# A change to a kernel

A Trainium2 kernel in raw Bass. Each change is traced through the code before it is run; then its result is given, and at the end why.

## The inputs

From the reference program:

~~~python
kernel_name = 'mk_cond_resid_d2_seqx_r4_52c477'
_drawn_inputs = setup_inputs
def setup_inputs(seed: int=0):
    np.random.seed(seed)
    _w = jnp.asarray
    def _rec_inputs():
        import jax
        import jax.numpy as jnp
        _rk = jax.random.key(seed)
        x = -0.000125 + 0.9999 * jax.random.normal(jax.random.fold_in(_rk, 1), (8, 256, 1024), jnp.float32)
        _lenS = 256 - jax.random.randint(jax.random.fold_in(_rk, 7), (8,), 0, max(1, 256 // 4) + 1, jnp.int32)
        _lenS2 = 256 - jax.random.randint(jax.random.fold_in(_rk, 8), (8,), 0, max(1, 256 // 4) + 1, jnp.int32)
        itok_B_0_7 = jax.random.randint(jax.random.fold_in(_rk, 11), (8,), 0, 8, jnp.int32)
        itok_B_0_15 = jax.random.randint(jax.random.fold_in(_rk, 12), (8,), 0, 16, jnp.int32)
        return (x, itok_B_0_7, itok_B_0_15)
    x, itok_B_0_7, itok_B_0_15 = _rec_inputs()
    def _L0_cond_setup():
        import jax, jax.numpy as jnp
        import numpy as np
        TOP_K = 2
        LANG_BIAS = 5.0
        SCALING = 32.0 / 16.0
        LANGUAGE_PAD_ID = -1
        key = jax.random.key(seed)
        ks = jax.random.split(key, 6)
        B, T, D, O, E, R = (4, 512, 1024, 1024, 8, 16)
        x = jax.random.normal(ks[0], (B, T, D), dtype=jnp.float32)
        language_ids = jax.random.randint(ks[1], (B,), 0, E).astype(jnp.int64)
        W = jax.random.normal(ks[2], (O, D), dtype=jnp.float32) * (1.0 / np.sqrt(D))
        Wr = jax.random.normal(ks[3], (E, D), dtype=jnp.float32) * (1.0 / np.sqrt(D))
        A = jax.random.normal(ks[4], (E, R, D), dtype=jnp.float32) * (1.0 / np.sqrt(D))
        Bm = jax.random.normal(ks[5], (O, R), dtype=jnp.float32) * 0.0
        Bm = jnp.broadcast_to(Bm, (E, O, R)) + jax.random.normal(ks[5], (E, O, R), dtype=jnp.float32) * 0.02
        return {'x': x, 'language_ids': language_ids, 'W': W, 'Wr': Wr, 'A': A, 'B': Bm}
    _L0_cond_all = _L0_cond_setup()
    _L0_cond_in = {k: v for k, v in _L0_cond_all.items() if k in ('W', 'Wr', 'A', 'B')}
    del _L0_cond_all
    def _L1_cond_setup():
        import jax, jax.numpy as jnp
        import numpy as np
        MAX_LORAS = 16
        IN, OUT = (1024, 1024)
        B, S = (8, 512)
        key = jax.random.key(seed)
        k1, k2, k3 = jax.random.split(key, 3)
        x = jax.random.normal(k1, (B, S, IN), dtype=jnp.float32)
        adapter_ids = jax.random.randint(k2, (B,), 0, MAX_LORAS)
        weight = jax.random.normal(k3, (MAX_LORAS, OUT, IN), dtype=jnp.float32) * 0.02
        return {'x': x, 'adapter_ids': adapter_ids, 'weight': weight}
    _L1_cond_all = _L1_cond_setup()
    _L1_cond_in = {k: v for k, v in _L1_cond_all.items() if k in ('weight',)}
    del _L1_cond_all
    return {'x': x, 'itok_B_0_7': itok_B_0_7, 'itok_B_0_15': itok_B_0_15, 'L0_cond_W': _L0_cond_in['W'], 'L0_cond_Wr': _L0_cond_in['Wr'], 'L0_cond_A': _L0_cond_in['A'], 'L0_cond_B': _L0_cond_in['B'], 'L1_cond_weight': _L1_cond_in['weight']}
def setup_inputs(seed=0):
    import zlib
    import numpy as np
    out = dict(_drawn_inputs(seed))
    spreads = {}
    factors = {'L0_cond_Wr': 4.977}
    for name, (base, spread) in spreads.items():
        noise = np.random.default_rng([zlib.crc32(name.encode()), seed]).standard_normal(out[name].shape)
        drawn = base * np.exp(spread * noise) if base else spread * noise
        out[name] = jnp.asarray(drawn.astype(out[name].dtype))
    for name, factor in factors.items():
        out[name] = (out[name] * factor).astype(out[name].dtype)
    return out
~~~

## The kernel

This version passes the check below. Parts that the changes do not touch are left out, as marked.

~~~python
import concourse.bass as bass
from concourse import mybir
from contextlib import ExitStack
def cond_resid_kernel(nc, x, lang_ids, adapter_ids, w0, wr, a, b, w1, out):
    F32 = mybir.dt.float32
    F32R = mybir.dt.float32r
    I32 = mybir.dt.int32
    U32 = mybir.dt.uint32
    ALU = mybir.AluOpType
    ACT = mybir.ActivationFunctionType
    NB, T, D = x.shape
    E, R, _ = a.shape
    NA = w1.shape[0]
    P = 128
    Q = 4
    S = P // Q
    DQ = D // Q
    M = D // P
    HM = M // 2
    HALF = 512
    XT = HALF // P
    TT = T // P
    SPANS = NB * T // (2 * HALF)
    ER = E * R
    FC = ER + E
# ... lines 26 to 33 stand in the diff
    QUARTERS = ("11", "22", "21", "12")
    ADDED = ("11", "22", "12")
    def product_end(s, i, r=HM - 1):
        first = 16 * (7 * s + AT[i])
# ... lines 38 to 40 left out
    def x_item(s, h, t):
        return ("x", s, h, t)
    GROUPS = 3
    NW1 = NB * M
    L1_OUTS = NB * 2 * TT
    OUTS = 4
    KEPT = 4
    RAW = 3
# ... lines 49 to 56 stand in the diff
    for n in range(NW1):
        SLOT["w1", n] = (N_LOADS + n) % RAW if n < EARLY else (n - EARLY + RAW) % RAW1
    ALL_LOADS = LOADS + [("w1", n) for n in range(NW1)]
    TURN_AT = {item: k for k, item in enumerate(ALL_LOADS)}
    FILLS, BEFORE = {}, {}
    for s in range(RAW1):
# ... lines 63 to 69 stand in the diff
    for i in (5, 4, 3):
        PIECES += [("bd",)] if i == 4 else []
        PIECES += [("u", i, r) for r in range(HM)] + [("x", 0, i, k) for k in range(HM)]
    for i in ORDER:
        PIECES += [("x", 1, i, k) for k in range(HM)]
    PIECE_AT = {p: k for k, p in enumerate(PIECES)}
# ... lines 76 to 83 left out
    UNIT_AT = {u: n for n, u in enumerate(UNITS)}
    x_rows = x.rearrange("n t d -> (n t) d")
    out_rows = out.rearrange("n t d -> (n t) d")
    a_rows = a.rearrange("e r d -> (e r) d")
    w1_rows = w1.rearrange("n o i -> (n o) i")
    b_pairs = b.rearrange("(c e) (s k) r -> c s e (k r)", c=Q, s=S)
    x1_kept = nc.dram_tensor("x1_kept", [NB, P, M, T], F32, kind="Internal").ap()
    ctx = ExitStack()
    with ctx:
        def sb(name, shape, dt=F32):
            return ctx.enter_context(nc.sbuf_tensor(name, shape, dt))
        def sem(name):
            return ctx.enter_context(nc.semaphore(name))
        OP = HM * HALF
        W_SHAPE, X_SHAPE, RING_SHAPE = [P, 10 * OP], [P, M, D], [P, RING, HALF]
        with nc.sbuf_tensor("weights_f32", W_SHAPE, F32) as weights_f, \
                nc.sbuf_tensor("turned_w_f32", X_SHAPE, F32) as turned_wf, \
                nc.sbuf_tensor("tokens_f32", X_SHAPE, F32) as tokens_f, \
                nc.sbuf_tensor("ring_f32", RING_SHAPE, F32) as ring_f:
# ... lines 103 to 107 left out
        bT_hi, bT_lo = sb("bT_hi", [ER, D], F32R), sb("bT_lo", [ER, D], F32R)
        bd_hi, bd_lo = sb("bd_hi", [ER, HALF], F32R), sb("bd_lo", [ER, HALF], F32R)
        gT_hi, gT_lo = sb("gT_hi", [ER, 2, HALF], F32R), sb("gT_lo", [ER, 2, HALF], F32R)
        fac = sb("fac", [P, M, ER + S])
        raw = sb("raw", [P, RAW, D])
        stage = sb("stage", [P, 2, D])
        ident = sb("ident", [P, P])
# ... lines 115 to 120 left out
        GT = 2 * XT
# ... lines 122 to 130 left out
        banks = ctx.enter_context(nc.psum_tensor("banks", [P, 8, HALF], F32))
# ... lines 132 to 134 left out
        def u_whole(i, low):
            at = op_at(f"{i}{'hl'[low]}")
            return weights[:, at:at + OP].rearrange("p (r f) -> p r f", r=HM)
        def quarter_w(i, r, of=turned_wf):
# ... lines 139 to 143 left out
        early_hi = weights[:, op_at("7h"):op_at("7h") + 2 * OP].rearrange("p (m f) -> p m f", m=M)
        early_lo = weights[:, op_at("6h"):op_at("6h") + 2 * OP].rearrange("p (m f) -> p m f", m=M)
# ... lines 146 to 150 left out
        def quarter_x(h, m, of=tokens_f):
            return of[:, h * XT:(h + 1) * XT, m * P:(m + 1) * P]
        def half_x(h, t, last):
            return tokens_f[:, h * XT + t, last * HALF:(last + 1) * HALF]
# ... lines 155 to 157 left out
        def unit(s, i, k, low, of=ring):
            return of[:, UNIT_AT[s, i, k, low] % RING].rearrange("p (t f) -> p t f", t=XT)
        def x_part(s, i, k, low):
            if s == 0 and i in (1, 2):
                return (early_lo if low else early_hi)[:, (HM if i == 2 else 0) + k].rearrange("p (t f) -> p t f", t=XT)
            if low and i in (7, 5, 4, 3):
                return own_place(i, k, tokens)
            return unit(s, i, k, low)
# ... lines 166 to 171 stand in the diff
                t = p[1]
                cut = slice(t * P, (t + 1) * P)
                return (tokens_f[:, t].rearrange("p (m f) -> p m f", m=M), early_hi[:, :, cut], early_lo[:, :, cut])
            if kind == "wt":
                r = p[1]
                pairs = weights[:, 0:4 * OP].rearrange("p (i l r f) -> p i l r f", i=2, l=2, r=HM)
                return (turned_wf[:, r].rearrange("p (i f) -> p i f", i=2), pairs[:, :, 0, r], pairs[:, :, 1, r])
            if kind == "b":
                return b_turned, bT_hi[:], bT_lo[:]
            if kind == "bd":
                return bd_sum, bd_hi[:], bd_lo[:]
            if kind == "u":
                _, i, r = p
                return s2_sum(r) if i == 6 else quarter_w(i, r), u_part(i, r, 0), u_part(i, r, 1)
            _, s, i, k = p
# ... lines 187 to 190 left out
            src = unit(s, i, k, 1, ring_f) if i == 6 else own_place(i, k, tokens_f)
            return src, x_part(s, i, k, 0), x_part(s, i, k, 1)
        def main_bank(s, r):
            return banks[:, (4 * s + r) % 8, :]
        def side_bank(s, r):
            return banks[:, (4 * s + 4 + r) % 8, :]
        def feature_bank(s, h, t):
            return (0 if s else 4) + 2 * h + t // 2
        def features_of(s, h):
            at = feature_bank(s, h, 0)
            return banks[:, at:at + 2, 0:2 * FC]
        def gT_ps(s):
            at = 0 if s else 4
            return banks[:, at:at + 2, :]
        def kept_slot(e):
            return stage[:].rearrange("p a (b f) -> p (a b) f", b=2)[:, e % KEPT]
        wr_raw = sums2[:, 0, 0:2 * P]
        spare = stage[:].rearrange("p s f -> p (s f)")
        h_all = spare[:, 0:GT * FC].rearrange("p (j f) -> p j f", j=GT)
        def scratch(k):
            at = GT * FC + k * GT * E
# ... lines 212 to 217 stand in the diff
        wr_zeroed = sem("wr_zeroed")
        consts = sem("consts")
        ones_added = sem("ones_added")
        transposed = sem("transposed")
        fac_done = sem("fac_done")
        setup = sem("setup")
        t1_done = sem("t1_done")
        t2_done = sem("t2_done")
# ... lines 226 to 232 left out
        hi_done = sem("hi_done")
        lo_done = sem("lo_done")
        steps = sem("steps")
        featured = sem("featured")
# ... lines 237 to 264 left out
        def featured_at(s, h, t):
            return GT * s + XT * h + t
        def w1_part(g, low):
            if g % GROUPS == 2:
                return turned_w[:, HM * low:HM * (low + 1)].rearrange("p s (m f) -> p (s m) f", m=2)
            at = 4 * OP * (g % GROUPS) + 2 * OP * low
            return weights[:, at:at + 2 * OP].rearrange("p (m f) -> p m f", m=M)
# ... lines 272 to 274 left out
        TURN_SLOT = [n % 2 if n < EARLY_TURNS else (n - EARLY_TURNS + 2) % W1_TURNS for n in range(NW1)]
        TURN_BEFORE = [max((k for k in range(n) if TURN_SLOT[k] == TURN_SLOT[n]), default=None) for n in range(NW1)]
        def w1_turn(n):
            at = 8 * OP + TURN_SLOT[n] * D
            return weights_f[:, at:at + D]
        def x1_place(row, low, of=tokens):
            at = (row % 2) * XT + (0 if low else 2)
            return of[:, at:at + 2]
        def x1_landed(row):
            if row == 0:
                return x1_place(row, 1, tokens_f)
            if row == 1:
                return turned_wf[:, HM:HM + 2]
# ... lines 288 to 290 left out
        def raw_tile(slot):
            return raw[:, slot] if slot < RAW else ring_f[:, 2 * (slot - RAW):2 * (slot - RAW) + 2]\
                .rearrange("p s f -> p (s f)")
        def l1_bank(o):
            return banks[:, (o + 4) % 8, :]
        block = ctx.enter_context(nc.Block())
        @block.sync
        def _(sp):
            def fill(item, rows):
                s = SLOT[item]
# ... lines 301 to 315 stand in the diff
                else:
                    fill(item, w0.rearrange("(q m s) d -> m s q d", m=M, s=S)[item[1]])
            def load_w1(n):
                item = ("w1", n)
                if BEFORE[item]:
                    sp.wait_ge(transposed, TURN_AT[BEFORE[item]] + 1)
# ... lines 322 to 327 stand in the diff
            ids = [sp.value_load(adapters[0:1, r:r + 1], min_val=0, max_val=NA - 1) for r in range(NB)]
            for n in range(NW1):
                load_w1(n)
        @block.gpsimd
        def _(pool):
            nc.gpsimd.memset(wr_raw, 0.0).then_inc(wr_zeroed, 1)
            nc.gpsimd.memset(ident[:], 0.0).then_inc(consts, 1)
            nc.gpsimd.iota(iota_i[:], [[1, E]], base=0, channel_multiplier=0).then_inc(consts, 1)
            pool.wait_ge(consts, 1)
            nc.gpsimd.affine_select(out=ident[:], in_=ident[:], compare_op=ALU.not_equal, fill=1.0, base=0,
                                    pattern=[[-1, P]], channel_multiplier=1).then_inc(consts, 1)
            pool.wait_ge(consts, 3)
            def add_ones(item):
                m = item[1] % M
                spot = raw_tile(SLOT[item]).rearrange("p (q j) -> p q j", q=Q)[:, :, m * S:(m + 1) * S]
# ... lines 343 to 351 stand in the diff
                a21, a22 = quarter_w(5, r), quarter_w(4, r)
                nc.gpsimd.tensor_tensor(a21, a21, a22, ALU.add).then_inc(s1_done, 1)
            for r in range(HM):
                make_s1(r)
            for n in range(NW1):
                add_ones(("w1", n))
        @block.vector
        def _(dve):
            def turn(item):
                src = raw_tile(SLOT[item])
                if item[0] == "w":
                    dve.wait_ge(ones_added, item[1] + 1)
                    dst = turned_wf[:, item[1]]
                else:
                    dve.wait_ge(raw_loaded[SLOT[item]], FILLS[item] * (Q * 16))
                if item[0] == "b":
                    dve.wait_ge(steps, product_end(0, 2))
# ... lines 369 to 384 stand in the diff
                    dve.wait_ge(s1_done, p[2] + 1)
                if p[0] == "u" and p[1] == 7:
                    dve.wait_ge(s2_done, p[2] + 1)
                if p[0] == "x" and p[2] == 3:
                    dve.wait_ge(t3_done, (p[1] + 1) * XT)
                _, high_part, low_part = sides(p)
                nc.vector.tensor_tensor(low_part, sides(p)[0], high_part.bitcast(F32), ALU.subtract).then_inc(lo_done, 1)
            def lows(kind, *which):
                for r in range(HM):
                    low((kind, *which, r))
            def make_t1(s, t):
                dve.wait_ge(transposed, TURN_AT[x_item(s, 1, t)] + 1)
                dve.wait_ge(featured, featured_at(s, 0, t) + 1)
                dve.wait_ge(lo_done, PIECE_AT[("x", 1, 1, HM - 1) if s else ("xt", t)] + 1)
                nc.vector.tensor_tensor(half_x(0, t, 0), half_x(1, t, 0), half_x(0, t, 0), ALU.subtract)\
                    .then_inc(t1_done, 1)
            def make_t2(s, k):
                if s == 0:
                    dve.wait_ge(t1_done, k + 1)
                    dst, b22, t1 = t2_early[:, :, k * P:(k + 1) * P], half_x(1, k, 1), half_x(0, k, 0)
                    b22, t1 = (v.rearrange("p (m f) -> p m f", m=HM) for v in (b22, t1))
                else:
                    dve.wait_ge(t1_done, 2 * XT)
                    dve.wait_ge(steps, k_end(*UNITS[UNIT_AT[1, 6, k, 1] - RING][0:3]))
                    dst, b22, t1 = unit(1, 6, k, 1, ring_f), quarter_x(1, HM + k), quarter_x(0, k)
                nc.vector.tensor_tensor(dst, b22, t1, ALU.subtract).then_inc(t2_done, 1)
            def make_t3(s, t):
                dve.wait_ge(featured, featured_at(s, 1, t) + 1)
                dve.wait_ge(t1_done, s * XT + t + 1)
                nc.vector.tensor_tensor(half_x(1, t, 0), half_x(1, t, 1), half_x(1, t, 0), ALU.subtract)\
                    .then_inc(t3_done, 1)
            def make_t4(s, k):
                dve.wait_ge(t2_done, s * HM + k + 1)
                if s == 0:
                    b21 = half_x(0, k, 1).rearrange("p (m f) -> p m f", m=HM)
# ... lines 420 to 422 left out
                nc.vector.tensor_tensor(b21, b21, t2, ALU.subtract).then_inc(t4_done, 1)
            def sum_bd():
                nc.vector.tensor_tensor(bd_sum, b_turned[:, 0:HALF], b_turned[:, HALF:D], ALU.subtract)\
                    .then_inc(bd_summed, 1)
            def make_s4(r):
                dve.wait_ge(s2_done, r + 1)
                a12 = quarter_w(3, r)
                nc.vector.tensor_tensor(a12, a12, s2_sum(r), ALU.subtract).then_inc(s4_done, 1)
# ... lines 431 to 436 stand in the diff
                dve.wait_ge(s3_done, r + 1)
                nc.vector.tensor_tensor(s2_sum(r), quarter_w(4, r), quarter_w(7, r), ALU.subtract).then_inc(s2_done, 1)
            def make_gates(s):
                at = lambda step: s * GATE_STEPS + step
                dve.wait_ge(h_copied, 2 * s + 2)
                nc.vector.tensor_tensor(
                    logits.rearrange("p (r t) e -> p r t e", t=TT),
                    h_all[:, :, ER:FC].rearrange("p (r t) e -> p r t e", t=TT),
                    bias[:, s * HM:(s + 1) * HM, :].unsqueeze(2).to_broadcast([P, HM, TT, E]),
                    ALU.add).then_inc(gate_steps, 1)
                dve.wait_ge(gate_steps, at(1))
# ... lines 448 to 451 left out
                dve.wait_ge(gate_steps, at(2))
                nc.vector.tensor_tensor(drop[:], top[:, :, 1], largest[:], ALU.subtract).then_inc(drop_ready, 1)
# ... lines 454 to 456 left out
                dve.wait_ge(gate_steps, at(3))
                nc.vector.tensor_copy(pick[:], top_i[:, :, 0:2]).then_inc(gate_steps, 1)
                dve.wait_ge(second_ready, s + 1)
                nc.vector.tensor_scalar(total[:], second[:], 1.0, None, ALU.add).then_inc(gate_steps, 1)
                dve.wait_ge(gate_steps, at(5))
# ... lines 462 to 465 left out
                dve.wait_ge(gate_steps, at(6))
# ... lines 467 to 469 left out
                dve.wait_ge(gate_steps, at(7))
# ... lines 471 to 474 left out
                dve.wait_ge(gate_steps, at(8))
                nc.vector.tensor_tensor(gates, hot1, hot2, ALU.add).then_inc(gate_steps, 1)
                dve.wait_ge(gate_steps, at(9))
                h = h_all[:, :, 0:ER].rearrange("p j (e r) -> p j e r", e=E)
                nc.vector.tensor_tensor(h, h, gates.unsqueeze(3).to_broadcast([P, GT, E, R]), ALU.mult)\
                    .then_inc(gate_steps, 1)
            def gT_low(s):
                dve.wait_ge(gT_hi_done, s + 1)
                nc.vector.tensor_tensor(gT_lo[:], gT_ps(s), gT_hi[:].bitcast(F32), ALU.subtract).then_inc(gT_done, 1)
            def add_p1(s, r):
                dve.wait_ge(steps, product_end(s, 2, r))
                dve.wait_ge(p1_copied, HM * s + r + 1)
                nc.vector.tensor_tensor(sums13[:, r], side_bank(s, r), sums13[:, r], ALU.add).then_inc(p1_added, 1)
            def add_up(s, quarter, r):
# ... lines 489 to 491 left out
                elif quarter == "22":
# ... lines 493 to 499 left out
                nc.vector.tensor_tensor(kept_slot(e), side_bank(s, r), part, ALU.add).then_inc(summed_up, 1)
            def x1_low(row):
                for j in range(2):
                    dve.wait_ge(x1_hi_done, 2 * row + j + 1)
                    nc.vector.tensor_tensor(x1_place(row, 1)[:, j], x1_landed(row)[:, j],
                                            x1_place(row, 0)[:, j].bitcast(F32), ALU.subtract).then_inc(x1_ready, 1)
            def turn_w1(n):
                item = ("w1", n)
                dve.wait_ge(ones_added, M + n + 1)
# ... lines 509 to 512 left out
                nc.vector.transpose(w1_turn(n).rearrange("p (m q s) -> p q m s", m=M, q=Q),
                                    raw_tile(SLOT[item]).rearrange("p (q m j) -> p q m j", q=Q, m=M))\
                    .then_inc(transposed, 1)
            def low_w1(n):
# ... lines 517 to 563 stand in the diff
            make_s3(0)
            make_s2(0)
            turn(("w", 5))
            low(("x", 0, 6, 3))
# ... lines 568 to 570 left out
            turn(("w", 6))
# ... lines 572 to 574 left out
            turn(("w", 7))
# ... lines 576 to 578 left out
            for t in range(XT):
# ... lines 580 to 590 left out
            turn(("b",))
# ... lines 592 to 595 left out
            def span(s):
# ... lines 597 to 611 left out
                else:
                    sum_bd()
                    for t in range(XT):
# ... lines 615 to 628 left out
                if s == 0:
                    for t in range(XT):
                        turn(x_item(1, 0, t))
# ... lines 632 to 641 left out
            turn(x_item(1, 1, 0))
            for r in range(HM):
                add_up(0, "12", r)
            for t in range(1, XT):
                turn(x_item(1, 1, t))
            low(("x", 1, 1, 2))
            low(("x", 1, 1, 3))
            for t in range(XT):
                make_t1(1, t)
            make_gates(1)
            for t in range(XT):
# ... lines 653 to 672 left out
            for n in range(10, NW1):
                turn_w1(n)
                low_w1(n - 1)
                if n > M + 2 and n % M == 2:
                    x1_low(n // M)
            low_w1(NW1 - 1)
        @block.scalar
        def _(act):
            act.wait_ge(wr_zeroed, 1)
            for c in range(Q):
                act.dma_start(wr_raw[c * S:c * S + E, :], wr[:, c * DQ:(c + 1) * DQ]).then_inc(wr_loaded, 16)
            act.dma_start(lang_i[:], lang_ids.partition_broadcast(P)).then_inc(lang_loaded, 16)
# ... lines 685 to 692 stand in the diff
                    act.wait_ge(transposed, TURN_AT["b",] + 1)
                elif kind == "bd":
                    act.wait_ge(bd_summed, 1)
                elif kind == "u":
                    _, i, r = p
                    if i == 6:
                        act.wait_ge(s2_done, r + 1)
                        act.wait_ge(steps, product_end(0, 1))
                    elif i == 7:
                        act.wait_ge(s3_done, r + 1)
                        act.wait_ge(steps, product_end(0, 1))
                    elif i == 5:
                        act.wait_ge(s1_done, r + 1)
                        act.wait_ge(steps, product_end(0, 2))
                    elif i == 4:
                        act.wait_ge(transposed, TURN_AT["w", HM + r] + 1)
                        act.wait_ge(t4_done, XT)
                    else:
                        act.wait_ge(s4_done, r + 1)
                        act.wait_ge(lo_done, PIECE_AT["bd",] + 1)
                else:
                    _, s, i, k = p
                    if i == 6:
                        act.wait_ge(t2_done, HM * s + k + 1)
                    elif i == 7:
                        act.wait_ge(t3_done, (s + 1) * XT)
                    elif i == 5:
                        act.wait_ge(t1_done, (s + 1) * XT)
                    elif i == 4:
                        act.wait_ge(t4_done, s * HM + (HM if s == 0 else k + 1))
                    else:
                        act.wait_ge(transposed, TURN_AT[x_item(s, 1 if i == 3 else 0, XT - 1)] + 1)
                    if UNIT_AT[s, i, k, 0] >= RING:
                        last = UNITS[UNIT_AT[s, i, k, 0] - RING]
                        act.wait_ge(steps, k_end(*last[0:3]))
                    if i in (1, 2):
                        last = UNITS[UNIT_AT[s, i, k, 1] - RING]
                        act.wait_ge(steps, k_end(*last[0:3]))
                nc.scalar.activation(sides(p)[1], sides(p)[0], ACT.Copy).then_inc(hi_done, 1)
            def highs(kind, *which):
                for r in range(HM):
                    high((kind, *which, r))
            def copy_h(s, h):
                act.wait_ge(featured, featured_at(s, h, XT - 1) + 1)
# ... lines 737 to 739 left out
                nc.scalar.activation(h_all[:, h * XT:(h + 1) * XT, :].rearrange("p (k i) f -> p k (i f)", i=2),
                                     features_of(s, h), ACT.Copy).then_inc(h_copied, 1)
# ... lines 742 to 744 left out
            def gT_high(s):
# ... lines 746 to 748 left out
                nc.scalar.activation(gT_hi[:], gT_ps(s), ACT.Copy).then_inc(gT_hi_done, 1)
            def copy_p1(s, r):
                act.wait_ge(steps, product_end(s, 1, r))
                if s:
                    act.wait_ge(summed_up, added_at(0, "22", r) + 1)
                nc.scalar.activation(sums13[:, r], main_bank(s, r), ACT.Copy).then_inc(p1_copied, 1)
            def copy_u2(s, r):
# ... lines 756 to 758 left out
                else:
                    act.wait_ge(s4_done, r + 1)
                    act.wait_ge(lo_done, PIECE_AT["u", 6, r] + 1)
                nc.scalar.activation(sums2[:, r], main_bank(s, r), ACT.Copy).then_inc(u2_copied, 1)
            def copy_u3(s, r):
                act.wait_ge(steps, product_end(s, 7, r))
                act.wait_ge(summed_up, added_at(s, "11", r) + 1)
                nc.scalar.activation(sums13[:, r], main_bank(s, r), ACT.Copy).then_inc(u3_copied, 1)
# ... lines 767 to 779 left out
            def copy_c21(s, r):
# ... lines 781 to 783 left out
                nc.scalar.activation(kept_slot(e), main_bank(s, r), ACT.Copy).then_inc(c21_copied, 1)
            def load_x1(row):
                if row < 2:
                    act.wait_ge(steps, product_end(1, 4))
                elif row == 3:
                    act.wait_ge(summed_up, added_at(1, "12", HM - 1) + 1)
                elif row >= 4:
# ... lines 791 to 795 left out
            def x1_high(row):
# ... lines 797 to 799 left out
                elif row >= 2:
                    act.wait_ge(l1_ready, (row - 1) * 2 * TT)
                for j in range(2):
                    nc.scalar.activation(x1_place(row, 0)[:, j], x1_landed(row)[:, j],
                                         ACT.Copy).then_inc(x1_hi_done, 1)
            def high_w1(n):
                g = n // HM
                act.wait_ge(transposed, TURN_AT["w1", n] + 1)
# ... lines 808 to 811 left out
                nc.scalar.activation(w1_dest(n, 0), w1_turn(n).rearrange("p (m f) -> p m f", m=M), ACT.Copy)\
                    .then_inc(w1_hi_done, 1)
            def put_out(o):
# ... lines 815 to 821 left out
                nc.scalar.activation(sums13[:, s].rearrange("p (q k s) -> p q k s", q=Q, k=HM),
                                     l1_bank(o).rearrange("p (k q s) -> p q k s", q=Q, k=HM),
                                     ACT.Copy).then_inc(l1_copied, 1)
                act.wait_ge(l1_copied, o + 1)
# ... lines 826 to 846 stand in the diff
            highs("x", 0, 7)
            exponentials(0)
            for r in range(HM):
                copy_u2(0, r)
            high(("b",))
            gT_high(0)
            def span(s):
# ... lines 854 to 862 left out
                else:
                    high(("bd",))
# ... lines 865 to 889 left out
            for r in range(HM):
                copy_p1(1, r)
# ... lines 892 to 902 left out
            for o in range(L1_OUTS):
                for n in range(M + 2 + 2 * o, M + 2 + 2 * o + 2):
# ... lines 905 to 910 left out
                elif last == 0 and row + 3 < NB:
                    load_x1(row + 3)
                elif last == 2 * TT - 1 and row + 2 < NB:
                    x1_high(row + 2)
            for s in range(OUTS):
                act.wait_ge(stored[s], L1_OUTS // OUTS * 16)
        @block.tensor
        def _(pe):
# ... lines 919 to 936 stand in the diff
                x_hi, x_lo = x_part(s, i, k, 0), x_part(s, i, k, 1)
                nc.tensor.matmul(ps, u_hi, x_hi, start=first and k == 0, stop=False, skip_group_check=True)
                nc.tensor.matmul(ps, u_hi, x_lo, start=False, stop=False, skip_group_check=True)
                nc.tensor.matmul(ps, u_lo, x_hi, start=False, stop=k == HM - 1, skip_group_check=True)\
                    .then_inc(steps, 1)
            def lora(s, quarter, r):
                m = r + (HM if quarter[0] == "2" else 0)
                half = 1 if quarter[1] == "2" else 0
                ps = main_bank(s, r) if quarter == "21" else side_bank(s, r)
                c = slice(m * P, (m + 1) * P)
                b_hi, b_lo = (bd_hi[:, c], bd_lo[:, c]) if quarter == "12" else (bT_hi[:, c], bT_lo[:, c])
                nc.tensor.matmul(ps, b_hi, gT_hi[:, half, :], start=quarter == "11", stop=False, skip_group_check=True)
                nc.tensor.matmul(ps, b_hi, gT_lo[:, half, :], start=False, stop=False, skip_group_check=True)
                nc.tensor.matmul(ps, b_lo, gT_hi[:, half, :], start=False, stop=True,
                                 skip_group_check=True).then_inc(lora_done, 1)
            def turn_gated(s):
                pe.wait_ge(gate_steps, (s + 1) * GATE_STEPS)
                pe.wait_ge(p1_added, HM * s + 2)
                for j in range(GT):
                    turn_g = nc.tensor.transpose(gT_ps(s)[:, j // XT, (j % XT) * P:(j % XT + 1) * P],
                                                 h_all[:, j, 0:ER], ident[:])
                turn_g.then_inc(gT_turned, 1)
            def whole_piece(s, i, k):
                pe.wait_ge(lo_done, PIECE_AT["x", s, i, HM - 1 if (s, i) == (0, 6) else k] + 1)
                if s == 0 and k == 0:
                    pe.wait_ge(lo_done, PIECE_AT["u", i, HM - 1] + 1)
            def first_products():
                for r in range(HM):
# ... lines 965 to 970 stand in the diff
                    for k in range(HM):
                        step(0, 2, k, r, side_bank(0, r), True)
            def product(s, i, wait_bank, first, bank, ks=range(HM)):
# ... lines 974 to 979 left out
            def span(s):
# ... lines 981 to 985 left out
                pe.wait_ge(lo_done, PIECE_AT["b",] + 1)
# ... lines 987 to 993 left out
                for r in range(HM):
                    lora(s, "21", r)
                product(s, 3, lambda r: pe.wait_ge(summed_up, added_at(s, "22", r) + 1), False, side_bank)
# ... lines 997 to 1005 stand in the diff
            features(1, 1)
            product(1, 1, lambda r: pe.wait_ge(summed_up, added_at(0, "12", r) + 1), True, main_bank)
            product(1, 2, lambda r: pe.wait_ge(h_copied, 3 + r // 2), True, side_bank)
            span(1)
            for row in range(NB):
                pe.wait_ge(x1_ready, 2 * (row + 1))
                for j in range(2):
                    g = 2 * row + j
                    pe.wait_ge(w1_ready, (g + 1) * HM)
                    for t in range(TT):
# ... lines 1016 to 1018 left out
                        elif o < 2 * HM:
# ... lines 1020 to 1023 left out
                        for m in range(M):
# ... lines 1025 to 1028 left out
                            mm = nc.tensor.matmul(l1_bank(o), x_lo, w_hi, start=False, stop=m == M - 1)
                        mm.then_inc(l1_ready, 1)
_INS = ['x', 'itok_B_0_7', 'itok_B_0_15', 'L0_cond_W', 'L0_cond_Wr', 'L0_cond_A', 'L0_cond_B', 'L1_cond_weight']
_OUTS = [((8, 256, 1024), 'float32')]
def kernel(**inputs):
# ... lines 1034 to 1039 left out
    for name in _INS:
        a = _np.ascontiguousarray(inputs[name])
        arrays[f"in_{name}_dram"] = a
        args.append(nc.dram_tensor(f"in_{name}_dram", a.shape, _mybir.dt.from_np(a.dtype), kind="ExternalInput").ap())
    for i, (shape, dtype) in enumerate(_OUTS):
        dt = _mybir.dt.from_np(_np.dtype(dtype))
        args.append(nc.dram_tensor(f"out_{i}_dram", shape, dt, kind="ExternalOutput").ap())
# ... lines 1047 to 1050 left out
~~~

## The check

Each version is built for the chip and then run in the instruction-level simulator with its race detector on. The run must end, and the outputs must be finite and agree with the reference within bounds. A version can fail by a data race, a semaphore race, a deadlock, NaN or inf, wrong values, a read of memory that it has not written, or a refusal by the build. The simulator fills memory that was never written with NaN and refuses most reads of bytes that still belong to an earlier tile. The race detector takes semaphore waits and drains, with what follows from them, as order. Queue order serves between TensorE's matmuls and transposes, except in the row-tile case below; on another engine it does not order a compute instruction's write after an earlier compute instruction's read, whatever the distance. It also counts as data races, when nothing orders them, two engines on one PSUM bank and 32-partition quadrant, reads included; two matmuls from different row tiles of one tiling mode into one bank and quadrant; and two Pool instructions in which different Q7 cores both read or both write the same 16 partitions, the cores being counted from each operand's start partition. A wait on an engine's compute instruction covers its earlier compute instructions. Most reads of SBUF or PSUM bytes last written under another tensor's name are refused, padding included.

## Change 1, to the kernel above

~~~diff
--- before.py
+++ after.py
@@ -26,8 +26,7 @@
     LANG_BIAS = 5.0
     SCALING = 2.0
     GATE_STEPS = 10
-    WARM = 44
-    FILL = 12
+    WARM = 12
     assert ER == P and M == 8 and T == 2 * P and SPANS == 2 and HALF == HM * P
     ORDER = (1, 2, 6, 7, 5, 4, 3)
     AT = {i: j for j, i in enumerate(ORDER)}
@@ -49,8 +48,10 @@
     RAW1 = 5
     EARLY = 9
     EARLY_TURNS = 8
-    LOADS = ([("a",)] + [x_item(0, 0, t) for t in range(XT)] + [("w", m) for m in range(HM)] +
-             [x_item(0, 1, t) for t in range(XT)] + [("w", m) for m in range(HM, M)] + [("b",)] +
+    FRONT = [("a",)] + [x_item(0, 0, t) for t in range(XT)] + [("w", 0)]
+    FRONT_AT = {item: k for k, item in enumerate(FRONT)}
+    FRONT_BANK = (0, 2, 6, 0, 2, 6)
+    LOADS = ([("w", m) for m in range(1, HM)] + [x_item(0, 1, t) for t in range(XT)] + [("w", m) for m in range(HM, M)] + [("b",)] +
              [x_item(1, h, t) for h in range(2) for t in range(XT)])
     N_LOADS = len(LOADS)
     SLOT = {item: k % RAW for k, item in enumerate(LOADS)}
@@ -63,7 +64,7 @@
         here = [item for item in ALL_LOADS if SLOT[item] == s]
         for k, item in enumerate(here):
             FILLS[item] = k + 1
-            BEFORE[item] = here[k - 1] if k else None
+            BEFORE[item] = here[k - 1] if k else FRONT[s] if s < RAW else None
     PIECES = [("xt", t) for t in range(XT)] + [("wt", r) for r in range(HM)]
     PIECES += [("x", 0, 6, t) for t in range(XT)] + [("u", 6, r) for r in range(HM)]
     PIECES += [("u", 7, r) for r in range(HM)] + [("x", 0, 7, k) for k in range(HM)] + [("b",)]
@@ -166,6 +167,11 @@
         assert [UNIT_AT[0, 6, k, low] for k in range(HM) for low in range(2)] == list(range(RING))
         def t2_by_tile(t, low):
             return ring[:, low::2, t * P:(t + 1) * P]
+        def front_ps(item):
+            at = FRONT_BANK[FRONT_AT[item]]
+            return banks[:, at:at + 2, :]
+        def front_tiles(item):
+            return front_ps(item).rearrange("p b (m f) -> p (b m) f", f=P)
         def sides(p):
             kind = p[0]
             if kind == "xt":
@@ -212,6 +218,10 @@
             return spare[:, at:at + GT * E].rearrange("p (j e) -> p j e", j=GT)
         logits, top, hot1, hot2, gates = (scratch(k) for k in range(5))
         raw_loaded = [sem(f"raw_loaded{s}") for s in range(RAW1)]
+        front_loaded = [sem(f"front_loaded{k}") for k in range(len(FRONT))]
+        front_turned = sem("front_turned")
+        front_copied_act = sem("front_copied_act")
+        front_copied_dve = sem("front_copied_dve")
         wr_loaded = sem("wr_loaded")
         lang_loaded = sem("lang_loaded")
         adapters_loaded = sem("adapters_loaded")
@@ -301,15 +311,24 @@
                 for c in range(Q):
                     sp.dma_start(raw_tile(s)[c * S:(c + 1) * S, :].rearrange("p (q j) -> p q j", q=Q),
                                  rows[:, :, c * DQ:(c + 1) * DQ]).then_inc(raw_loaded[s], 16)
+            def load_front(k):
+                item = FRONT[k]
+                if item[0] == "a":
+                    rows = a_rows[:, :]
+                elif item[0] == "x":
+                    rows = x_rows[item[3] * P:(item[3] + 1) * P, :]
+                else:
+                    rows = w0.rearrange("(q m s) d -> m q s d", m=M, s=S)[0]
+                sp.dma_start(raw_tile(k), rows).then_inc(front_loaded[k], 16)
             def load(item):
-                if BEFORE[item]:
+                if BEFORE[item] in FRONT_AT:
+                    sp.wait_ge(front_turned, FRONT_AT[BEFORE[item]] + 1)
+                elif BEFORE[item]:
                     sp.wait_ge(transposed, TURN_AT[BEFORE[item]] + 1)
                 if item[0] == "b":
                     for c in range(Q):
                         sp.dma_start(raw_tile(SLOT[item])[c * S:(c + 1) * S, :].rearrange("p (e f) -> p e f", e=E // Q),
                                      b_pairs[c]).then_inc(raw_loaded[SLOT[item]], 16)
-                elif item[0] == "a":
-                    fill(item, a_rows[:, :].rearrange("(q s) d -> s q d", s=S))
                 elif item[0] == "x":
                     t0 = item[1] * 2 * HALF + item[2] * HALF + item[3] * P
                     fill(item, x_rows[t0:t0 + P, :].rearrange("(q s) d -> s q d", s=S))
@@ -322,6 +341,8 @@
                 else:
                     sp.wait_ge(steps, product_end(1, 3))
                 fill(item, w1_rows[bass.ds(ids[n // M] * D, D), :].rearrange("(q m s) d -> m s q d", m=M, s=S)[n % M])
+            for k in range(len(FRONT)):
+                load_front(k)
             for item in LOADS:
                 load(item)
             sp.wait_ge(adapters_loaded, 16)
@@ -343,9 +364,27 @@
                 pool.wait_ge(raw_loaded[SLOT[item]], FILLS[item] * (Q * 16))
                 nc.gpsimd.tensor_tensor(spot, spot, ident[:].rearrange("p (q j) -> p q j", q=Q), ALU.add)\
                     .then_inc(ones_added, 1)
-            for m in range(HM):
+            def make_t1(t):
+                pool.wait_ge(transposed, TURN_AT[x_item(0, 1, t)] + 1)
+                pool.wait_ge(featured, featured_at(0, 0, t) + 1)
+                if t == 0:
+                    pool.wait_ge(lo_done, PIECE_AT["wt", HM - 1] + 1)
+                else:
+                    pool.wait_ge(t2_done, t)
+                nc.gpsimd.tensor_tensor(half_x(0, t, 0), half_x(1, t, 0), half_x(0, t, 0), ALU.subtract)\
+                    .then_inc(t1_done, 1)
+            pool.wait_ge(front_loaded[FRONT_AT["w", 0]], 16)
+            spot = raw_tile(FRONT_AT["w", 0]).rearrange("p (q m j) -> p m q j", q=Q, m=M)[:, 0]
+            nc.gpsimd.tensor_tensor(spot, spot, ident[:].rearrange("p (q j) -> p q j", q=Q), ALU.add)\
+                .then_inc(ones_added, 1)
+            for m in range(1, HM):
                 add_ones(("w", m))
-            for r in range(HM):
+            make_t1(0)
+            make_t1(1)
+            make_t1(2)
+            add_ones(("w", HM))
+            make_t1(3)
+            for r in range(1, HM):
                 add_ones(("w", HM + r))
             def make_s1(r):
                 pool.wait_ge(gate_steps, GATE_STEPS)
@@ -369,16 +408,12 @@
                     nc.vector.transpose(b_turned.rearrange("p (m q k) -> p k q m", m=M, q=Q),
                                         src.rearrange("p (e k r) -> p k e r", e=E // Q, r=R)).then_inc(transposed, 1)
                     return
-                if item[0] == "a":
-                    nc.vector.transpose(fac[:, :, 0:ER].rearrange("p m (q s) -> p q m s", q=Q),
-                                        src.rearrange("p (q m j) -> p q m j", q=Q, m=M)).then_inc(transposed, 1)
-                    return
                 if item[0] == "x":
                     if item[1] == 1:
                         dve.wait_ge(steps, product_end(0, 3 if item[2] else 4))
                     dst = tokens_f[:, item[2] * XT + item[3]]
                 nc.vector.transpose(dst.rearrange("p (m q s) -> p q m s", m=M, q=Q),
-                                    src.rearrange("p (q m j) -> p q m j", q=Q, m=M)).then_inc(transposed, 1)
+                                    src.rearrange("p (q j m) -> p q m j", q=Q, m=M)).then_inc(transposed, 1)
             def low(p):
                 dve.wait_ge(hi_done, PIECE_AT[p] + 1)
                 if p[0] == "u" and p[1] == 4:
@@ -431,6 +466,8 @@
             def make_s3(r):
                 dve.wait_ge(transposed, TURN_AT["w", HM + r] + 1)
                 dve.wait_ge(lo_done, PIECE_AT["wt", r] + 1)
+                if r == 0:
+                    dve.wait_ge(front_copied_act, 4)
                 a11, a21 = quarter_w(7, r), quarter_w(5, r)
                 nc.vector.tensor_tensor(a11, a11, a21, ALU.subtract).then_inc(s3_done, 1)
             def make_s2(r):
@@ -517,47 +554,43 @@
                 dve.wait_ge(w1_hi_done, n + 1)
                 nc.vector.tensor_tensor(w1_dest(n, 1), w1_turn(n).rearrange("p (m f) -> p m f", m=M),
                                         w1_dest(n, 0).bitcast(F32), ALU.subtract).then_inc(w1_ready, 1)
-            turn(("a",))
-            turn(x_item(0, 0, 0))
+            def copy_front(t):
+                dve.wait_ge(front_turned, FRONT_AT[x_item(0, 0, t)] + 1)
+                nc.vector.tensor_copy(tokens_f[:, t].rearrange("p (b f) -> p b f", b=2), front_ps(x_item(0, 0, t)))\
+                    .then_inc(front_copied_dve, 1)
             dve.wait_ge(wr_loaded, Q * 16)
-            nc.vector.transpose(fac[:, :, ER:ER + S], wr_raw.rearrange("p (m j) -> p m j", m=M)).then_inc(fac_done, 1)
-            turn(x_item(0, 0, 1))
-            low(("xt", 0))
+            nc.vector.transpose(fac[:, :, ER:ER + S], wr_raw.rearrange("p (j m) -> p m j", m=M)).then_inc(fac_done, 1)
             dve.wait_ge(consts, 3)
             nc.vector.tensor_copy(iota_f[:], iota_i[:]).then_inc(setup, 1)
             dve.wait_ge(lang_loaded, 16)
             nc.vector.tensor_copy(lang_f[:], lang_i[:]).then_inc(setup, 1)
-            turn(x_item(0, 0, 2))
             dve.wait_ge(setup, 2)
             nc.vector.tensor_tensor(bias[:], iota_f[:].unsqueeze(1).to_broadcast([P, NB, E]),
                                     lang_f[:].unsqueeze(2).to_broadcast([P, NB, E]), ALU.is_equal).then_inc(setup, 1)
-            low(("xt", 1))
             dve.wait_ge(setup, 3)
             nc.vector.tensor_scalar(bias[:], bias[:], LANG_BIAS, None, ALU.mult).then_inc(setup, 1)
-            turn(x_item(0, 0, 3))
+            copy_front(0)
+            low(("xt", 0))
+            copy_front(2)
+            low(("xt", 1))
             low(("xt", 2))
-            turn(("w", 0))
             low(("xt", 3))
+            low(("wt", 0))
             turn(("w", 1))
-            low(("wt", 0))
             turn(("w", 2))
             low(("wt", 1))
             turn(("w", 3))
             low(("wt", 2))
             turn(x_item(0, 1, 0))
             low(("wt", 3))
-            make_t1(0, 0)
             turn(x_item(0, 1, 1))
             make_t2(0, 0)
-            make_t1(0, 1)
             turn(x_item(0, 1, 2))
             low(("x", 0, 6, 0))
             make_t2(0, 1)
-            make_t1(0, 2)
             turn(x_item(0, 1, 3))
             low(("x", 0, 6, 1))
             make_t2(0, 2)
-            make_t1(0, 3)
             turn(("w", 4))
             low(("x", 0, 6, 2))
             make_t2(0, 3)
@@ -685,8 +718,12 @@
             act.dma_start(adapters[:], adapter_ids.unsqueeze(0)).then_inc(adapters_loaded, 16)
             def high(p):
                 kind = p[0]
-                if kind == "xt":
-                    act.wait_ge(transposed, TURN_AT[x_item(0, 0, p[1])] + 1)
+                if kind == "xt" and p[1] % 2 == 0:
+                    act.wait_ge(front_copied_dve, p[1] // 2 + 1)
+                elif kind == "xt":
+                    act.wait_ge(front_copied_act, p[1] // 2 + 2)
+                elif kind == "wt" and p[1] == 0:
+                    act.wait_ge(front_copied_act, 4)
                 elif kind == "wt":
                     act.wait_ge(transposed, TURN_AT["w", p[1]] + 1)
                 elif kind == "b":
@@ -826,21 +863,31 @@
                 dst = out_rows[row * T + t * P:row * T + (t + 1) * P, :]\
                     .rearrange("p (q h f) -> h p q f", q=Q, h=2)[half]
                 act.dma_start(dst, sums13[:, s].rearrange("p (q f) -> p q f", q=Q)).then_inc(stored[s], 16)
-            for t in range(XT):
-                high(("xt", t))
+            def copy_front(item):
+                act.wait_ge(front_turned, FRONT_AT[item] + 1)
+                if item[0] == "a":
+                    dst, src = fac[:, :, 0:ER], front_tiles(item)
+                else:
+                    dst = (tokens_f[:, item[3]] if item[0] == "x" else turned_wf[:, 0])
+                    dst, src = dst.rearrange("p (b f) -> p b f", b=2), front_ps(item)
+                nc.scalar.activation(dst, src, ACT.Copy).then_inc(front_copied_act, 1)
+            copy_front(("a",))
+            high(("xt", 0))
+            copy_front(x_item(0, 0, 1))
+            high(("xt", 1))
+            copy_front(x_item(0, 0, 3))
+            high(("xt", 2))
+            high(("xt", 3))
+            copy_front(("w", 0))
             high(("wt", 0))
             high(("wt", 1))
             high(("wt", 2))
             copy_h(0, 0)
             high(("wt", 3))
-            copy_p1(0, 0)
-            copy_p1(0, 1)
-            high(("x", 0, 6, 0))
-            high(("x", 0, 6, 1))
-            copy_p1(0, 2)
-            high(("x", 0, 6, 2))
-            copy_p1(0, 3)
-            high(("x", 0, 6, 3))
+            for r in range(HM):
+                copy_p1(0, r)
+            for t in range(XT):
+                high(("x", 0, 6, t))
             copy_h(0, 1)
             highs("u", 6)
             highs("u", 7)
@@ -919,18 +966,40 @@
             pe.wait_ge(consts, 3)
             for _ in range(WARM):
                 nc.tensor.matmul(banks[:, 0, 0:P], ident[:], ident[:], start=True, stop=True)
-            def features(s, h):
+            def turn_front(item):
+                k = FRONT_AT[item]
+                if item[0] == "w":
+                    pe.wait_ge(ones_added, 1)
+                    pe.wait_ge(front_copied_act, 2)
+                else:
+                    pe.wait_ge(front_loaded[k], 16)
+                if item == x_item(0, 0, 2):
+                    pe.wait_ge(front_copied_act, 1)
+                elif item == x_item(0, 0, 3):
+                    pe.wait_ge(front_copied_dve, 1)
+                rows = raw_tile(k).rearrange("p (k m) -> p m k", m=M)
+                for m in range(M):
+                    turn = nc.tensor.transpose(front_tiles(item)[:, m], rows[:, m], ident[:])
+                turn.then_inc(front_turned, 1)
+            def feature(s, h, t):
                 if s == 0 and h == 0:
-                    pe.wait_ge(fac_done, 1)
-                for t in range(XT):
+                    if t == 0:
+                        pe.wait_ge(fac_done, 1)
+                    if t % 2 == 0:
+                        pe.wait_ge(front_copied_dve, t // 2 + 1)
+                    pe.wait_ge(front_copied_act, (1, 2, 2, 3)[t])
+                else:
                     if s and t % 2 == 0:
                         pe.wait_ge(c21_copied, 2 * h + t // 2 + 1)
                     pe.wait_ge(transposed, TURN_AT[x_item(s, h, t)] + 1)
-                    xT = tokens_f[:, h * XT + t].rearrange("p (m f) -> p m f", m=M)
-                    ps = banks[:, feature_bank(s, h, t), (t % 2) * FC:(t % 2 + 1) * FC]
-                    for m in range(M):
-                        mm = nc.tensor.matmul(ps, xT[:, m, :], fac[:, m, 0:FC], start=m == 0, stop=m == M - 1)
-                    mm.then_inc(featured, 1)
+                xT = tokens_f[:, h * XT + t].rearrange("p (m f) -> p m f", m=M)
+                ps = banks[:, feature_bank(s, h, t), (t % 2) * FC:(t % 2 + 1) * FC]
+                for m in range(M):
+                    mm = nc.tensor.matmul(ps, xT[:, m, :], fac[:, m, 0:FC], start=m == 0, stop=m == M - 1)
+                mm.then_inc(featured, 1)
+            def features(s, h):
+                for t in range(XT):
+                    feature(s, h, t)
             def step(s, i, k, r, bank, first):
                 ps = bank.rearrange("p (t f) -> p t f", t=XT)
                 u_hi, u_lo = (u_part(i, r, low)[:, k * P:(k + 1) * P] for low in range(2))
@@ -965,6 +1034,7 @@
                     pe.wait_ge(lo_done, PIECE_AT["wt", r] + 1)
                     for k in range(HM):
                         step(0, 1, k, r, main_bank(0, r), True)
+                pe.wait_ge(front_copied_act, 4)
                 features(0, 1)
                 for r in range(HM):
                     pe.wait_ge(h_copied, 1 + r // 2)
@@ -997,9 +1067,16 @@
                 pe.wait_ge(lo_done, PIECE_AT["bd",] + 1)
                 for r in range(HM):
                     lora(s, "12", r)
-            features(0, 0)
-            for _ in range(FILL):
-                nc.tensor.matmul(banks[:, 0, 0:P], ident[:], ident[:], start=True, stop=True)
+            turn_front(("a",))
+            turn_front(x_item(0, 0, 0))
+            turn_front(x_item(0, 0, 1))
+            feature(0, 0, 0)
+            turn_front(x_item(0, 0, 2))
+            turn_front(x_item(0, 0, 3))
+            feature(0, 0, 1)
+            turn_front(("w", 0))
+            feature(0, 0, 2)
+            feature(0, 0, 3)
             first_products()
             span(0)
             features(1, 0)
~~~

### Trace

1. The diff, in order.
   - Constants: `FILL` goes and `WARM` is 12.
   - `FRONT` = a, x(0,0,0..3), w0, with `FRONT_BANK` (0,2,6,0,2,6). `LOADS` now starts at w1. `BEFORE` falls back to `FRONT[s]`.
   - `front_ps`/`front_tiles` are two-bank PSUM views. Six `front_loaded` semaphores, `front_turned`, `front_copied_act` and `front_copied_dve` are new.
   - SP: `load_front` puts whole rows in `raw_tile(0..5)`, slots 3 to 5 being `ring_f` rows 0 to 5.
   - Pool: ones for w0, and span 0's `make_t1`.
   - DVE: the `a` branch of `turn` goes. The source view of `turn` becomes `"p (q j m) -> p q j m"`. `make_s3(0)` gains a wait, `wr_raw` is viewed `"p (j m) -> p m j"`, and `copy_front` takes x0 and x2.
   - ACT: new waits in `high`; `copy_front` takes a, x1, x3, w0; the `copy_p1` calls come before the x6 highs.
   - PE: `turn_front`, `feature`, and a wait before `features(0, 1)`.

2. Slots and counters. `N_LOADS` goes from 26 to 20, and both are 2 modulo 3, so the early w1 slots stay where they were. w1, w2, w3 take slots 0, 1, 2 behind `front_turned` 1, 2, 3. w4 is index 7, slot 1, after x(0,1,1). The DVE turns run w1..w3, x(0,1,0..3), w4..w7, b, x(1,...), in `TURN_AT` order. A stale key for w0 or x(0,0,t)? `high` branches away for both, `feature` uses copy counts, and the printed uses for i = 1, 2 at s = 0 never occur in `PIECES`. Lines left out cannot be checked.

3. PSUM reuse by the front. WARM writes bank 0 and a is turned into 0-1; both are TensorE. x2 goes to 0-1 behind `front_copied_act` 1 (a). x3 goes to 2-3 behind `front_copied_dve` 1 (x0). w0 goes to 6-7 behind `front_copied_act` 2 (x1). Span 0 features for h = 0 use banks 4 and 5. Product 1 writes banks 0..3: features 2 and 3 have already waited for DVE count 2 and ACT count 3, so x2 and x3 are out. `features(0, 1)` in banks 6 and 7 waits `front_copied_act` 4. No bank is shared in flight.

4. Could the start stall? ACT runs copy a, high xt0 (DVE 1), copy x1, high xt1, copy x3, and so on. PE turns a, x0, x1 on load semaphores, after `consts`; feature 0 needs `fac_done`, DVE's first instruction after `wr_loaded`, and the copies of a and x0. Behind it, x2 needs its load and a's copy. `copy_front(2)` needs `front_turned` 4, which needs nothing later on DVE. On Pool, `make_t1(1)` waits `t2_done` 1, which DVE posts after `t1_done` 1. w4's ones come after t1(2), and DVE calls `turn(("w", 4))` after `make_t2(0, 2)`. t1(3) needs `t2_done` 3, posted by then. The chain drains.

5. Ring bytes. PE reads w0 from `ring_f` rows 4-5, written by DMA under that name. The first `ring` write for x6 comes on ACT after `copy_front(("w", 0))`, which waited `front_turned` 6. DVE's lows follow `hi_done`. Ordered, and same-name at each read.

6. Layout of the front path. `rows = raw_tile(k).rearrange("p (k m) -> p m k", m=M)` gives chunk m, partition k, the feature d = 8k + m. For `wr`, `wr_raw` partition 32c + e, column j*8 + m, lands in partition 32c + j, chunk m: feature 256c + 8j + m = 8(32c + j) + m. That agrees. The first-half tokens, A, Wr and w0 all use d = 8k + m.

7. Layout of `turn`. `fill` leaves feature 256c + d' in partition group c, column d' of each row group q. To match step 6, block (q, m) must gather d' = 8j + m over j, that is, a view of shape [P,4,8,32] with j innermost at step 8. The printed view is `"p (q j m) -> p q j m"`: it only splits a contiguous row and permutes nothing, so its shape is [P,4,32,8]. Is the gather supplied by the destination? `dst.rearrange("p (m q s) -> p q m s", ...)` is unchanged and walks q, m, then 32 rows s.

8. What the engine makes of it. The source streams in the same contiguous order as the old `"p q m j"`. The Trainium skill says the VectorE transpose works on 32×32 blocks. Each block of 32 consecutive columns therefore goes to the next (q, m) block. Take q = 0, block 1: columns 32..63 land in chunk 1, partitions 32c + 0..31, so partition 32c + j of chunk 1 holds feature 256c + 32 + j. The front layout wants 256c + 8j + 1 there. For c = 0, j = 0 that is feature 32 against feature 1. The old layout survives in every turned tile.

9. Would the build refuse the differing shapes [4,8,32] and [4,32,8]? The passing `b` turn already pairs a destination `"p k q m"` of [32,4,8] with a source `"p k e r"` of [32,2,16], so unequal dims with equal counts are accepted and 32-element groups are taken from the stream. Refusal is possible but not supported by the printed code. The w0 front load, [128,1024] against [4,32,1024], is a smaller doubt of the same kind; the element order is right.

10. Consequence. `feature(0, 1, t)` multiplies old-layout x(0,1,t) by `fac`, which holds features 8k + m: the contraction pairs unrelated features. `make_t1` subtracts new-layout `half_x(0, t, 0)` from old-layout `half_x(1, t, 0)`. w1..w3 in the old layout meet first-half tokens in the new one in product 1. Does `add_ones` hide any of it? It edits raw columns before the turn and stays right for its own row, so the identity is scrambled along with the weights. Everything is finite but unrelated to the reference.

11. Remaining places. w0's ones: partition 32q + s holds row 256q + s, and the spot column 256q + j with `ident` adds 1 where s = j, as wanted. `turn_w1` keeps its own old view and layer 1 keeps its own layout, so it is untouched.

12. Weighing. Ordering, banks and counts close on the printed waits. The unpermuted source view in `turn` mixes two feature orders within each contraction on every schedule, with finite numbers. A build refusal over shapes ranks second, since `b` shows unequal shapes passing. The forecast is wrong values.

Verdict before the run: it gives wrong values (chance of passing: 5 in 100).

### Result

The version passed the check. It also gave the right result on a Trainium2 chip.

## Why change 1 passed

A near version failed with a data race:

~~~text
PsumBankConflict: PSUM bank conflict (core 0): DVE READ(banks) and the earlier Activation READ(banks) both use PSUM bank 2, partitions 0-31, and nothing orders them: the earlier instruction is Activation instruction #8 and engine DVE is only synchronized with Activation instructions through #0.
Prior Instruction I-2677 : ACT Activation wait:S[front_turned]>=2 out=[dt.float32r@weights_set+12288:[[20480, 128], [512, 8], [1, 128]]] in=[dt.float32@banks_set+1024:[[4096, 128], [1, 1024]], 0, 1, 0] func=ActivationFunctionType.Copy  update:S[hi_done]++1
[cut]
~~~

From that version to this one (the hunks that bear on the fault; 3 others are left out):

~~~diff
--- before.py
+++ after.py
@@ -178,10 +178,9 @@
                 t = p[1]
                 cut = slice(t * P, (t + 1) * P)
-                return front_tiles(x_item(0, 0, t)), early_hi[:, :, cut], early_lo[:, :, cut]
+                return (tokens_f[:, t].rearrange("p (m f) -> p m f", m=M), early_hi[:, :, cut], early_lo[:, :, cut])
             if kind == "wt":
                 r = p[1]
                 pairs = weights[:, 0:4 * OP].rearrange("p (i l r f) -> p i l r f", i=2, l=2, r=HM)
-                turned = turned_wf[:, r].rearrange("p (i f) -> p i f", i=2) if r else front_ps(("w", 0))
-                return turned, pairs[:, :, 0, r], pairs[:, :, 1, r]
+                return (turned_wf[:, r].rearrange("p (i f) -> p i f", i=2), pairs[:, :, 0, r], pairs[:, :, 1, r])
             if kind == "b":
                 return b_turned, bT_hi[:], bT_lo[:]
@@ -720,8 +719,10 @@
             def high(p):
                 kind = p[0]
-                if kind == "xt":
-                    act.wait_ge(front_turned, FRONT_AT[x_item(0, 0, p[1])] + 1)
+                if kind == "xt" and p[1] % 2 == 0:
+                    act.wait_ge(front_copied_dve, p[1] // 2 + 1)
+                elif kind == "xt":
+                    act.wait_ge(front_copied_act, p[1] // 2 + 2)
                 elif kind == "wt" and p[1] == 0:
-                    act.wait_ge(front_turned, FRONT_AT["w", 0] + 1)
+                    act.wait_ge(front_copied_act, 4)
                 elif kind == "wt":
                     act.wait_ge(transposed, TURN_AT["w", p[1]] + 1)
@@ -873,11 +874,11 @@
             copy_front(("a",))
             high(("xt", 0))
+            copy_front(x_item(0, 0, 1))
             high(("xt", 1))
-            copy_front(x_item(0, 0, 1))
+            copy_front(x_item(0, 0, 3))
             high(("xt", 2))
             high(("xt", 3))
-            copy_front(x_item(0, 0, 3))
+            copy_front(("w", 0))
             high(("wt", 0))
-            copy_front(("w", 0))
             high(("wt", 1))
             high(("wt", 2))
~~~

The near version failed because two engines read one PSUM bank while nothing ordered them. Each front item gets a two-bank pair, and both ACT and DVE need x(0,0,t). In the near version `sides` returned `front_tiles(x_item(0, 0, t))`, so `high(("xt", 0))` read PSUM directly after waiting only for `front_turned`. The message shows that read: ACT, `in=banks_set+1024` (bank 2), `wait:S[front_turned]>=2`, `update:S[hi_done]++1`. The DVE read of bank 2 is likely `copy_front(0)`, which waits on the same PE count and not on ACT.

Here `sides` returns `tokens_f[:, t]` for "xt" and `turned_wf[:, r]` for "wt", so every front item has one reader: DVE for x0 and x2, ACT for a, x1, x3 and w0. The highs wait for the copy: `front_copied_dve` for even t, `front_copied_act` for odd t and w0. When a pair is reused, PE waits on the earlier reader's count (1 for a, DVE 1 for x0, 2 for x1). The message and the Trainium skill's PSUM page agree that read against read on one bank and quadrant collides.

The values hold because the front path, `wr_raw` and `turn` all place feature 8(32c + j) + m at partition 32c + j of chunk m.

The trace in hindsight. Step 7 is the false step, and step 1 already carries its misquote. Both quote the new source view of `turn` as `"p (q j m) -> p q j m"`; the printed line is `src.rearrange("p (q j m) -> p q m j", q=Q, m=M)`. That has shape [P,4,8,32] with j innermost at step 8, exactly the gather step 7 itself asks for. Block (q, m) then puts feature 256c + 8j + m at partition 32c + j, as the front does. Rereading the diff line, or comparing it with the `wr_raw` view `"p (j m) -> p m j"`, would have shown it. Steps 8 and 10 and the forecast fall with it, and step 9's shape doubt about `turn` is empty, since source and destination dims match.

Step 3 ended with `No bank is shared in flight` after checking only PE's reuse of banks. It never asked whether DVE and ACT both read one item's pair, the near version's fault. The single reader of each item in `sides` and `copy_front` closes that.

To carry over. When PSUM results gain consumers on two engines, check that each bank is read by one of them or that a semaphore orders the reads; when a feature order changes, check the permuted side of each printed rearrange character by character before following its layout.
